# A change to a kernel

A Trainium2 kernel in raw Bass for eight cores. Each change is traced through the code before it is run; then its result is given, and at the end why.

## The inputs

From the reference program:

~~~python
kernel_name = 'mk_decoder_postln_d2_seqx_r8_70b428'
~~~

The reference program's inputs, by name, type and shape, before any split over the cores:

~~~text
x: float32 [8, 256, 128]
ctx_1024: float32 [8, 512, 128]
L0_attn_Wq: float32 [128, 128]
L0_attn_bq: float32 [128]
L0_attn_Wk: float32 [128, 128]
L0_attn_bk: float32 [128]
L0_attn_Wv: float32 [128, 128]
L0_attn_bv: float32 [128]
L0_attn_Wo: float32 [128, 128]
L0_attn_norm_w: float32 [8]
L0_xattn_Wq: float32 [128, 128]
L0_xattn_bq: float32 [128]
L0_xattn_Wk: float32 [128, 128]
L0_xattn_bk: float32 [128]
L0_xattn_Wv: float32 [128, 128]
L0_xattn_bv: float32 [128]
L0_xattn_Wo: float32 [128, 128]
L0_xattn_bo: float32 [128]
L0_ffn_w1: float32 [512, 128]
L0_ffn_conv_w: float32 [512, 1, 3]
L0_ffn_conv_b: float32 [512]
L0_ffn_w2: float32 [128, 512]
L1_attn_wq: float32 [128, 128]
L1_attn_wk: float32 [128, 128]
L1_attn_wv: float32 [128, 128]
L1_attn_wgq: float32 [128, 64]
L1_attn_wgk: float32 [128, 64]
L1_attn_wgv: float32 [128, 64]
L1_attn_r_out_w: float32 [64, 128]
L1_attn_gate_local_w: float32 [16, 8]
L1_attn_gate_remote_w: float32 [16, 8]
L1_attn_w_out: float32 [128, 128]
L1_xattn_ln_g: float32 [128]
L1_xattn_ln_b: float32 [128]
L1_xattn_cln_g: float32 [128]
L1_xattn_cln_b: float32 [128]
L1_xattn_Wq: float32 [128, 1024]
L1_xattn_Wkv: float32 [128, 128]
L1_xattn_Wo: float32 [1024, 128]
L1_xattn_Wff1: float32 [128, 1024]
L1_xattn_Wff2: float32 [512, 128]
L1_ffn_up: float32 [8, 256, 128]
L1_ffn_gate: float32 [8, 256, 128]
L1_ffn_down: float32 [8, 128, 256]
L1_ffn_router: float32 [8, 128]
L1_ffn_w_up_s: float32 [256, 128]
L1_ffn_w_gate_s: float32 [256, 128]
L1_ffn_w_down_s: float32 [128, 256]
~~~

## The kernel

This version passes the check below. Parts that the changes do not touch are left out, as marked.

~~~python
from contextlib import ExitStack
import numpy as np
import concourse.bass as bass
from concourse import mybir
F32 = mybir.dt.float32
F16 = mybir.dt.float16
BF16 = mybir.dt.bfloat16
ALU = mybir.AluOpType
ACT = mybir.ActivationFunctionType
AX = mybir.AxisListType
NCORES, S, D, SC = 8, 256, 128, 512
P = 128
NT = S // P
NK = SC // P
NH, DH = 16, 8
NG, HG = 4, 4
ROWS = P // HG
ONE_ROW = 3 * DH
HID = 512
NLH, NL = 8, 64
LCH = S // NL
WIN = 32
XH, XD = 16, 64
NP = XH // 2
FFC = HID // P
NE, EH = 8, 256
EPS = 1e-5
RMS_EPS = float(np.finfo(np.float32).eps)
LIFT = 2.0 ** 8
LEAST = 1e-18
ROUND = 1.5 * 2.0 ** 23
NEG = -1e30
KEYS = (0, S, P + WIN)
UNITS = (NG, 2 * NG)
LAYER = sum(UNITS)
LATENT_BANK = (7, 0)
RING = 6
LAG = (3, 3, 3, 2, 3, 5)
CAUSAL_LAG = (1, 2)
PER_GROUP = (1, 2)
def unit(L, t, i):
    g, kt = (i, 0) if t == 0 else (i // 2, i % 2 if L < 2 else 1 - i % 2)
    return LAYER * L + UNITS[0] * t + i, g, kt, WIN if (L, t, kt) == (2, 1, 0) else P
ON_POOL = (10, 170)
def on_pool(t, i):
    return ON_POOL[t] >> i & 1 == 1
def on_diagonal(t, i):
    return t == 0 or i % 2 == 1
SINGLE_PS = {name: n + 1 for n, name in enumerate(("kc", "rmsT", "v1", "wsum", "cnT", "xk", "xv", "g", "rt", "us"))}
CAUSAL_COUNT, causal_made = {}, [0, 0]
for t_ in range(2):
    for i_ in range(UNITS[t_]):
        if on_diagonal(t_, i_):
            causal_made[on_pool(t_, i_)] += 1
            CAUSAL_COUNT[t_, i_] = causal_made[on_pool(t_, i_)]
HEAD_STEP = HG * ROWS + DH
FILL = {
    'start': 10, ('qkv', 1): 1, ('stacks', 0): 28, ('stacks', 1): 1, (0, 0, 0): 49, (0, 0, 1): 8, (0, 0, 5): 8, (1, 0, 4): 2,
    (1, 0, 5): 2, (1, 1, 5): 12, (1, 1, 6): 12, (1, 1, 7): 24, (1, 1, 8): 24, (1, 1, 9): 12, (1, 1, 10): 12, (2, 1, 4): 12,
    (2, 1, 5): 2, (2, 1, 6): 1, (2, 1, 7): 2, (2, 1, 8): 10, (2, 1, 9): 8, (2, 1, 10): 4, ('ffn', 2): 27, 'hidden': 1,
    ('window', 0): 43, ('window', 4): 11, ('to_wide', 0): 8, ('to_wide', 1): 4, ('to_wide', 2): 34, 'norm': 34,
}
AT_00 = (0, 2, 3, 4)
AT_01 = (2, 2, 5, 5, 6, 6, 7, 1, 1, 2, 3, 4, 8, 8, 10)
AT_10 = (0, 1, 3, 4, 5, 5, 6, 6)
AT_11 = (0, 3, 4, 9, 0, 1, 3, 9)
AT_20 = (0, 1, 1, 2, 4, 5)
AT_21 = (0, 1, 4, 4, 4, 5, 8, 8, 12)
def units_before(L, t):
    return LAYER * L + UNITS[0] * t
def groups_before(L, t):
    return NG * (NT * (L - 1) + t)
def tile(t):
    return slice(t * P, t * P + P)
def spans(columns):
    at, n = {}, 0
    for name, width in columns:
        at[name] = (n, n + width)
        n += width
    return at, n
W_LOADS = (
    [("qkv0", 384), ("o0", 128)],
    [("k1", 128), ("v1", 128), ("q1", 128), ("o1", 128), ("cols", 6)],
    [("q2", 128), ("k2", 128), ("v2", 128), ("gq", 64), ("gk", 64), ("gv", 64), ("rout", 128), ("o2", 128)],
    [("xk", 128), ("xv", 64), ("xq", XH * P), ("xo", XH * XD), ("ff1", 2 * HID), ("ff2", HID)],
    [("router", NE), ("ugs", 2 * EH), ("downs", 2 * D), ("ug", NE * 2 * EH), ("down", 2 * NE * D)],
)
W_COLS = [c for load in W_LOADS for c in load]
W_AT, W_ALL = spans(W_COLS)
R_LOADS = ([("b0", 384), ("nw", DH), ("nws", DH)], [("bv1", 128), ("bo1", 128), ("cb", HID), ("gates", 256)])
R_COLS = [c for load in R_LOADS for c in load]
R_AT, R_ALL = spans(R_COLS)
C_COLS = [("cos", NT * DH), ("sin", NT * DH), ("head", HG), ("one", 1),
          ("latm", NLH), ("idx", NE), ("tri", P)]
C_AT, C_ALL = spans(C_COLS)
def decoder_program(nc, x, ctx, w, w12, rows, convrows, cst, out):
    with ExitStack() as st:
        def sb(name, shape, dt=F32):
            return st.enter_context(nc.sbuf_tensor(name, shape, dt))
        class Signals(dict):
            def __missing__(self, name):
                self[name] = st.enter_context(nc.semaphore(name))
                return self[name]
        sig = Signals()
        class Steps:
            def __init__(self, default):
                self.default, self.count, self.last = default, {}, None
            def __call__(self, name=None):
                name = name or self.default
                self.count[name] = self.count.get(name, 0) + 1
                self.last = name
                return sig[name], 1
            def latest(self):
                return sig[self.last], self.count[self.last]
        area = [sb(f"AREA{n}", [P, width]) for n, width in enumerate((4096, 4096, 3072, 3072, 2048))]
        def view(n, lo, shape, dt=F32):
            size = int(np.prod(shape))
            a = area[n][:, lo:lo + (size if dt is F32 else size // 2)]
            a = a if dt is F32 else a.bitcast(dt)
            names = "abc"[:len(shape)]
            return a if len(shape) == 1 else a.rearrange(f"p ({' '.join(names)}) -> p {' '.join(names)}", **dict(zip(names, shape)))
        W = sb("W", [P, W_ALL])
        R = sb("R", [P, R_ALL])
        CST = sb("CST", [P, C_ALL])
        RAW12 = view(0, 0, [2 * HID])
        CONV = view(0, 2 * HID, [3, HID])
        WC = sb("WC", [P, 3, HID])
        W2Q = sb("W2Q", [P, HID // P, D], BF16)
        TERN = view(0, 5 * HID, [2, HID])
        wsum = sb("wsum", [P, 2])
        wcl = sb("wcl", [P, 4])
        ident = sb("ident", [P, P])
        ident16 = sb("ident16", [P, P], F16)
        identb = sb("identb", [P, P], BF16)
        ones = sb("ones", [P, P])
        powm = sb("powm", [P, 64])
        masks = sb("masks", [P, 2, 3, 256], BF16)
        maskl = sb("maskl", [P, NT, 512], BF16)
        cosw = sb("cosw", [P, NT, DH])
        sinw = sb("sinw", [P, NT, DH])
        WG = sb("WG", [P, 2 * NH])
        GPROD = sb("GPROD", [P, 2, D])
        def weight(name):
            a, b = W_AT[name]
            return W[:, a:b]
        def row(name):
            a, b = R_AT[name]
            return R[:, a:b]
        def const(name):
            a, b = C_AT[name]
            return CST[:, a:b]
        def column(n):
            a = W_AT["cols"][0]
            return W[:, a + n:a + n + 1]
        XIN = sb("XIN", [P, NT, D])
        CTX = sb("CTX", [P, NK, D])
        CN = sb("CN", [P, NK, D])
        X = sb("X", [P, NT, D])
        Y = sb("Y", [P, NT, D])
        XN = sb("XN", [P, NT, D])
        XT = sb("XT", [P, S])
        ZT = sb("ZT", [P, S])
        XNT = sb("XNT", [P, S])
        CTXT = sb("CTXT", [P, S])
        CNT = sb("CNT", [P, SC])
        XST = sb("XST", [P, S + 2])
        QK = view(1, 0 * 512, [NT, 2 * D])
        QR = view(1, 1 * 512, [NT, 2 * D])
        SQ = view(1, 2 * 512, [NT, 2 * D])
        QS = view(2, 0, [NT, 2 * D])
        ROT = view(1, 3 * 512, [NT, 2 * D])
        QE = view(1, 2048, [NT, NH, ROWS], F16)
        KE = view(1, 2560, [NT, NH, ROWS], F16)
        Q0 = view(1, 3072, [NG, S], F16)
        K0 = view(1, 3584, [NG, S], F16)
        QT = sb("QT", [P, NG, S], F16)
        HL = sb("HL", [P, 2, 2, S], F16)
        SEL = sb("SEL", [P, 2, 2, NG * P], F16)
        KS = sb("KS", [P, NG, S], F16)
        K4 = [sb("K4", [P, HG, NG, S], F16), view(4, 0, [HG, NG, S], F16)]
        V0 = sb("V0", [P, NT, D])
        VP = [sb(f"VP_{n}", [P, NT, NG * HEAD_STEP]) for n in range(2)]
        VP = VP + VP[0:1]
        ONE8 = sb("ONE8", [P, NG * (ROWS + DH)])
        REC = sb("REC", [P, S])
        RMST = sb("RMST", [P, S])
        RMSQ = sb("RMSQ", [P, NT, P])
        NMP = sb("NMP", [P, NT, NG, P], F16)
        PN = view(3, 0, [RING, 512])
        TH = view(2, 1 * 1024, [NT, HID])
        U = view(2, 2 * 1024, [NT, HID])
        HQ = sb("HQ", [P, NT, HID], BF16)
        HT = sb("HT", [P, NT, HID], BF16)
        XP = sb("XP", [P, 2 * NL])
        GQT = sb("GQT", [64, S])
        GKBD = sb("GKBD", [64, NLH * NL])
        VBD = sb("VBD", [P, 4, 18])
        LP = view(2, 0, [NT, 512])
        LPT = view(2, 1024, [NT, 512])
        REM = sb("REM", [P, NT, 64])
        REMT = sb("REMT", [64, S])
        WGT = sb("WGT", [P, 2, P])
        GATE = sb("GATE", [P, 2, S])
        REMG = sb("REMG", [P, S])
        KHL = sb("KHL", [P, SC], F16)
        KHX = sb("KHX", [P, SC], F16)
        V65 = sb("V65", [P, 2, NK, XD + 1], F16)
        QHI = view(1, 0, [NP, 2 * S], F16)
        QX = view(1, 2048, [NP, 2 * S], F16)
        NMW = sb("NMW", [P, NP, 4], F16)
        PX = view(0, 0, [2, NK, 512])
        OX = sb("OX", [P, 2, NT, 2, XD])
        OT = view(2, 0, [NP, S])
        FTH = view(3, 2048, [FFC, S])
        FF = view(2, 2048, [FFC, S])
        OHB = sb("OHB", [P, NT, NE], BF16)
        XM = view(3, 0, [NE, S])
        HS = view(4, 0 * 512, [2, S])
        THS = view(4, 1 * 512, [2, S])
        HM = view(4, 2 * 512, [2, S])
        THM = view(4, 3 * 512, [2, S])
        HME = view(0, 0, [2, NE, S])
        warm_up = sb("warm_up", [P, 1])
        LN_LIFT = sb("LN_LIFT", [P, 1])
        SM = sb("SM", [P, 512])
        PS = st.enter_context(nc.psum_tensor("PS", [P, 8, 512], F32))
        def bank(k, lo=0, n=512):
            return PS[:, k, lo:lo + n]
        def sm(a, n):
            return SM[:, a:a + n]
        STATS, MV, VAR, VAR2, RSTD, RSTD2 = 0, 36, 48, 54, 486, 492
        SSUM, RMS2, QMAX = 64, 128, 416
        AMAX, INV, SCALE, DESCALE = 192, 194, 196, 198
        LMAX, LREC = 232, 248
        XREC, LOGMAX, ONEHOT, FIRST = 336, 344, 352, 368
        PAD = 400
        CTX_BLOCK = NT
        FIRST_MAXIMA = (0, 2, 1, 3)
        QUERIES, KEYS_ = range(2)
        KEY_QUERY, QUERY_KEY0, QUERY_KEY1 = range(3)
        def halves(a, part):
            return a.bitcast(BF16)[:, 1::2] if part == 0 else a.bitcast(F16)[:, 0::2]
        block = st.enter_context(nc.Block())
        @block.sync
        def _(sp):
            def load_w(n):
                a, b = W_AT[W_LOADS[n][0][0]][0], W_AT[W_LOADS[n][-1][0]][1]
                sp.dma_start(W[:, a:b], w[:, a:b]).then_inc(sig[f"w_in{n}"], 16)
            def load_rows(n):
                a, b = R_AT[R_LOADS[n][0][0]][0], R_AT[R_LOADS[n][-1][0]][1]
                sp.dma_start(R[:, a:b], rows[:, a:b].to_broadcast([P, b - a])).then_inc(sig[f"rows_in{n}"], 16)
            sp.dma_start(XIN[:], x).then_inc(sig["x_in"], 16)
            load_w(0)
            sp.dma_start(CST[:], cst).then_inc(sig["cst_in"], 16)
            load_rows(0)
            sp.dma_start(CTX[:], ctx).then_inc(sig["ctx_in"], 16)
            load_w(1)
            sp.dma_start(RAW12[:], w12).then_inc(sig["w12_in"], 16)
            load_rows(1)
            sp.dma_start(CONV.rearrange("p k n -> p (k n)"), convrows.to_broadcast([P, 3 * HID])).then_inc(sig["conv_in"], 16)
            for n in (2, 3, 4):
                load_w(n)
            for t in range(NT):
                sp.wait_ge(sig["out"], t + 1)
                sp.dma_start(out[:, t, :], X[:, t, :]).then_inc(sig["stored"], 16)
            sp.wait_ge(sig["stored"], 16 * NT)
        @block.tensor
        def _(pe):
# ... lines 269 to 271 left out
            def single(name):
                done_once[0] += 1
                assert SINGLE_PS[name] == done_once[0]
                return sig["single_ps"], 1
            def nothing():
                pass
            def transpose_tiles(src, k, name, ready, counts):
                for t in range(NT):
                    pe.wait_ge(sig[ready], counts[t])
                    ins = tr(bank(k, t * P, P), src[:, t, :], ident[:])
                ins.then_inc(sig[name], 1)
            def transpose_tile(src, t, name, ready, n):
                pe.wait_ge(sig[ready], n)
                tr(bank(t, 0, P), src[:, t, :], ident[:]).then_inc(sig[name], 1)
            def stack(k, n, t):
                for g in range(NG):
                    for part in range(2):
                        ins = mm(bank(k, g * P, P), SEL[:, n, part, g * P:g * P + P], HL[:, part, n, tile(t)], start=part == 0, stop=part == 1)
                return ins
            scored = [0]
            def keep_warm(place, k=None):
                n = scored[0]
                if FILL.get(place) and k is None and n >= 2:
                    pe.wait_ge(sig["p"], n - 1)
                for _ in range(FILL.get(place, 0)):
                    mm(bank(4 + n % 2 if k is None else k, 0, P), identb[:], identb[:], start=True, stop=True)
# ... lines 298 to 314 left out
            def shift_rows(L, t, g):
                pe.wait_ge(sig["max"], units_before(L - 1, t) + (g + 1) * PER_GROUP[t])
                if g:
                    pe.wait_ge(sig["qs"], groups_before(L, t) + g)
                elif L == 2:
                    pe.wait_ge(sig["v2"], t + 1)
                    pe.wait_ge(sig["gate"], t + 1)
                    if t:
                        pe.wait_ge(sig["gqT"], 1)
                tr(bank(t).bitcast(F16)[:, 0:P], NMP[:, t, g, :], ident16[:]).then_inc(sig["nmT_ps"], 1)
# ... lines 325 to 367 left out
            def square_scales():
                pe.wait_ge(sig["rms"], 1)
                pe.wait_ge(sig["qkT"], 2)
                for t in range(NT):
                    ins = tr(bank(0, t * P, P), RMSQ[:, t, :], ident[:])
                ins.then_inc(*single("rmsT"))
            def ahead(L, t, g):
                if g + 1 < NG:
                    maxima(L, t, g + 1)
                if g < NG:
                    shift_rows(L, t, g)
            def lead(L, t):
                return [lambda: maxima(L, t, 0), lambda: ahead(L, t, 0)]
            def attention(L, t, side=(), at=()):
                for i in range(UNITS[t] + LAG[2 * L + t]):
                    keep_warm((L, t, i))
                    if i < UNITS[t]:
                        if L and i % PER_GROUP[t] == 0:
                            ahead(L, t, i // PER_GROUP[t] + 1)
                        scores(L, t, i)
                    if i >= LAG[2 * L + t]:
                        weigh(L, t, i - LAG[2 * L + t])
                    for step in [s for s, a in zip(side, at) if a == i]:
                        step()
            def out_project(L, t):
                o, w_ = bank(t, P, P), weight(("o0", "o1", "o2")[L])
                if L == 2:
                    pe.wait_ge(sig["remg"], 1)
                    mm(o, REMG[:, tile(t)], w_, start=True, stop=False)
                pe.wait_ge(sig["zT"], 2 * L + t + 1)
                mm(o, ZT[:, tile(t)], w_, start=L < 2, stop=True).then_inc(sig["o_ps"], 1)
            def x_transpose(t, ready, n):
                transpose_tile(X, t, "xT_ps", ready, t + 1)
            def queries1(t):
                pe.wait_ge(sig["xT"], 2 + t + 1)
                mm(bank(t, P, P), weight("q1"), XT[:, tile(t)], start=True, stop=True).then_inc(sig["qc_ps"], 1)
            def query_stack(t):
                pe.wait_ge(sig["qc"], t + 1)
                stack(6 + t, QUERIES, t).then_inc(sig["q_ps"], 1)
            def maxima(L, t, g):
                for u in range(g * PER_GROUP[t], (g + 1) * PER_GROUP[t]):
                    maxima_scores(L, t, u)
            def to_second(t):
                return [nothing, lambda: out_project(0, t), lambda: x_transpose(t, "x1", 0),
                        lambda: queries1(t), lambda: query_stack(t)]
            def to_ffn(t):
                return [nothing, lambda: out_project(1, t), lambda: transpose_tile(Y, t, "xsT_ps", "xs", t + 1)]
            def hidden_bias(t):
                pe.wait_ge(sig["max"], LAYER)
                mm(bank(2 + t), ones[0:1, :], row("cb")[0:1, :], start=True, stop=False)
            def hidden_tap(t, k):
                pe.wait_ge(sig["xsT"], 2 if (t, k) == (0, 2) or t else 1)
                pe.wait_ge(sig["wc"], k + 1)
                ins = mm(bank(2 + t), XST[:, t * P + k:t * P + k + P], WC[:, k, :], start=False, stop=k == 2)
                if k == 2:
                    ins.then_inc(sig["h_ps"], 1)
# ... lines 424 to 429 left out
            for t in range(NT):
                keep_warm(("qkv", t))
                pe.wait_ge(sig["xT"], t + 1)
                mm(bank(2 + t, 0, 384), XT[:, tile(t)], weight("qkv0"), start=True, stop=True).then_inc(sig["qkv_ps"], 1)
            transpose_tiles(CTX, 6, "cT_ps", "ctx_in", (16, 16))
            def stacks(t):
                keep_warm(("stacks", t))
                pe.wait_ge(sig["ident"], 2)
                pe.wait_ge(sig["qe" if t == 0 else "qe_pool"], 1)
                for n, e in enumerate((QE, KE)):
                    for g in range(NG):
                        ins = tr(bank(t).bitcast(F16)[:, (n * NG + g) * P:(n * NG + g) * P + P], e[:, t, HG * g:HG * g + HG, :], ident16[:])
                ins.then_inc(sig["qkT_ps"], 1)
            def keys1():
                pe.wait_ge(sig["cT"], 1)
                pe.wait_ge(sig["w_in1"], 16)
                pe.wait_ge(sig["qkv_used"], 1)
                mm(bank(2, 0, S), weight("k1"), CTXT[:], start=True, stop=True).then_inc(*single("kc"))
            def key_stack(t):
                pe.wait_ge(sig["kc"], 1)
                pe.wait_ge(sig["qkv_used"], t + 1)
                pe.wait_ge(sig["sel"], 1)
                stack(2 + t, KEYS_, t).then_inc(sig["k_ps"], 1)
            def values1():
                pe.wait_ge(sig["qkT"], 4)
                for t in range(NT):
                    ins = mm(bank(1, t * P, P), CTXT[:, tile(t)], weight("v1"), start=True, stop=True)
                ins.then_inc(*single("v1"))
            def weight_sums():
                pe.wait_ge(sig["wabs"], 1)
                pe.wait_ge(sig["v1"], 1)
                mm(bank(1, 0, 2), ones[:], wsum[:], start=True, stop=True).then_inc(*single("wsum"))
            stacks(0)
            attention(0, 0, [nothing, lambda: stacks(1), keys1, square_scales], AT_00)
            attention(0, 1, [lambda: key_stack(0), lambda: key_stack(1), nothing, values1, nothing, nothing, weight_sums] + to_second(0) + lead(1, 0) + to_second(1)[:1], AT_01)
            attention(1, 0, to_second(1)[1:] + lead(1, 1) + to_ffn(0)[:1], AT_10)
            attention(1, 1, [nothing, nothing] + to_ffn(0)[1:] + [nothing] * 3 + [lambda: hidden_bias(0)], AT_11)
            for n, step in enumerate(to_ffn(1)):
                keep_warm(("ffn", n))
                step()
                if n == 1:
                    hidden_bias(1)
                    hidden_tap(0, 0)
                    hidden_tap(0, 1)
            keep_warm("hidden")
            hidden_tap(0, 2)
            for k in range(3):
# ... lines 477 to 499 left out
            def queries_keys2(t):
                pe.wait_ge(sig["xT"], 4 + t + 1)
                pe.wait_ge(sig["w_in2"], 16)
                mm(bank(t, P, P), weight("q2"), XT[:, tile(t)], start=True, stop=True)
                mm(bank(t, 2 * P, P), weight("k2"), XT[:, tile(t)], start=True, stop=True).then_inc(sig["qc_ps"], 1)
            def stacks2(t):
                pe.wait_ge(sig["qc"], 2 + t + 1)
                pe.wait_ge(sig["xkv"], 1)
                stack(t, QUERIES, t).then_inc(sig["q_ps"], 1)
                stack(6 + t, KEYS_, t).then_inc(sig["k_ps"], 1)
            def values2(t):
                pe.wait_ge(sig["wg"], 1)
                pe.wait_ge(sig["q"], 2 + t + 1)
                mm(bank(t, 0, P), XT[:, tile(t)], weight("v2"), start=True, stop=True)
                for a in range(2):
                    ins = mm(bank(t, P + a * P, P), WGT[:, a, :], XT[:, tile(t)], start=True, stop=True)
                ins.then_inc(sig["v2_ps"], 1)
            def latent_stacks():
                pe.wait_ge(sig["xp"], 1)
                pe.wait_ge(sig["v2"], 2)
                pe.wait_ge(sig["gate"], 2)
                mm(PS[0:64, 1, 0:S], weight("gq"), XT[:], start=True, stop=True)
                mm(PS[0:64, 1, S:S + NL], weight("gk"), XP[:, 0:NL], start=True, stop=True)
                mm(PS[:, 1, S + NL:S + 2 * NL], XP[:], weight("gv"), start=True, stop=True).then_inc(*single("g"))
            def latent_scores(t):
                pe.wait_ge(sig["gqT"], 1)
                pe.wait_ge(sig["latent_set"], 1)
                if t == 0:
                    pe.wait_ge(sig["k4_2"], 2)
                else:
                    pe.wait_ge(sig["qs"], groups_before(2, 0) + NG)
                mm(bank(LATENT_BANK[t]), identb[:], maskl[:, t, :], start=True, stop=False)
                mm(bank(LATENT_BANK[t]), GQT[:, tile(t)], GKBD[:], start=False, stop=True).then_inc(sig["ls_ps"], 1)
            def latent_transpose(t):
                pe.wait_ge(sig["lp"], t + 1)
                for c in range(4):
                    ins = tr(bank(LATENT_BANK[t], c * P, P), LP[:, t, c * P:c * P + P], ident[:])
                ins.then_inc(sig["lpT_ps"], 1)
            def latent_weigh(t):
                pe.wait_ge(sig["lpT"], t + 1)
                for c in range(4):
                    ins = mm(bank(LATENT_BANK[t], c * 18, 18), LPT[:, t, c * P:c * P + P], VBD[:, c, :], start=True, stop=True)
                ins.then_inc(sig["rem_ps"], 1)
            def latent_back(t):
                pe.wait_ge(sig["rem"], t + 1)
                tr(PS[0:64, LATENT_BANK[t], 0:P], REM[:, t, :], ident[:]).then_inc(sig["remT_ps"], 1)
            def latent_out():
                pe.wait_ge(sig["remT"], NT)
                mm(bank(LATENT_BANK[1], 0, S), weight("rout")[0:64, :], REMT[:], start=True, stop=True).then_inc(sig["rem2_ps"], 1)
            def latents():
                return [lambda f=f: [f(t) for t in range(NT)] for f in (latent_scores, latent_transpose, latent_weigh, latent_back)] + [latent_out]
            def to_wide(t):
                return [nothing, lambda: out_project(2, t),
                        lambda: transpose_tile(XN, t, "xnT_ps", "xn", t + 1)]
            for n, step in enumerate([lambda: x_transpose(0, "x3", 2), lambda: queries_keys2(0), lambda: x_transpose(1, "x3", 2),
                                      lambda: stacks2(0), lambda: values2(0)] + lead(2, 0)):
                keep_warm(("window", n))
                step()
            attention(2, 0, [lambda: queries_keys2(1), lambda: stacks2(1), lambda: values2(1), latent_stacks] + lead(2, 1), AT_20)
            attention(2, 1, latents() + [nothing] + to_wide(0), AT_21)
            def first_wide_q(t):
                pe.wait_ge(sig["xnT"], t + 1)
                if t:
                    pe.wait_ge(sig["ql0"], 1)
                for n in range(2):
                    ins = mm(bank(0, n * S + t * P, P), weight("xq")[:, n * P:n * P + P], XNT[:, tile(t)], start=True, stop=True)
                ins.then_inc(sig["xq0_ps"], 1)
            def wide_q(c):
                pe.wait_ge(sig["ql"], c)
                for n in range(2):
                    h = 2 * c + n
                    ins = mm(bank(0, n * S, S), weight("xq")[:, h * P:h * P + P], XNT[:], start=True, stop=True)
                ins.then_inc(sig["xq_ps"], 1)
            def wide_max(c, m):
                n = 4 * c + (m if c else FIRST_MAXIMA.index(m))
                if n < 2:
                    pe.wait_ge(sig["qh0"], 1)
                else:
                    pe.wait_ge(sig["qh"], c + 1)
                    pe.wait_ge(sig["xmax"], n - 1)
                mm(bank(1 + n % 2 if n else 3), QHI[:, c, m * P:m * P + P], KHL[:], start=True, stop=True).then_inc(sig["xmx_ps"], 1)
            def wide_row(c):
                pe.wait_ge(sig["xmax"], 4 * c + 4)
                if c >= 3:
                    pe.wait_ge(sig["oT"], c - 2)
                for m in range(4):
                    ins = mm(PS[0:1, 6, m * P:m * P + P], NMW[:, c, m:m + 1], ident16[:], start=True, stop=True)
                ins.then_inc(sig["row_ps"], 1)
            def wide_scores(c, kt):
                n = NK * c + kt
                if kt == 0:
                    pe.wait_ge(sig["row"], c + 1)
                    pe.wait_ge(sig["ql"], c + 1)
                if n >= 2:
                    pe.wait_ge(sig["px"], n - 1)
                o = bank(3 + n % 2)
                mm(o, KHL[:, kt * P:kt * P + P], QHI[:, c, :], start=True, stop=False)
                mm(o, KHX[:, kt * P:kt * P + P], QX[:, c, :], start=False, stop=True).then_inc(sig["sx_ps"], 1)
# ... lines 598 to 613 left out
            def wide_out_transpose(c):
                pe.wait_ge(sig["ox"], c + 1)
                pe.wait_ge(sig["row"], min(c + 3, NP))
                for t in range(NT):
                    ins = tr(bank(6, t * P, P), OX[:, c % 2, t], ident[:])
                ins.then_inc(sig["oT_ps"], 1)
            def wide_out(c):
                pe.wait_ge(sig["oT"], c + 1)
                for t in range(NT):
                    mm(bank(7, t * P, P), OT[:, c, t * P:t * P + P], weight("xo")[:, c * P:c * P + P],
                       start=c == 0 and t == 0, stop=False, skip_group_check=True)
            def wide_ff(i):
                if i == 0:
                    pe.wait_ge(sig["ql"], NP)
                else:
                    pe.wait_ge(sig["ff"], i)
                mm(bank(0, 0, S), weight("ff1")[:, i * P:i * P + P], XNT[:], start=True, stop=True)
                mm(bank(0, S, S), weight("ff1")[:, HID + i * P:HID + i * P + P], XNT[:], start=True, stop=True).then_inc(sig["ff_ps"], 1)
            def wide_ff_out(i):
                pe.wait_ge(sig["ff"], i + 1)
                for t in range(NT):
                    mm(bank(7, t * P, P), FF[:, i, t * P:t * P + P], weight("ff2")[:, i * P:i * P + P],
                       start=False, stop=False, skip_group_check=True)
            first_wide_q(0)
            for n, step in enumerate(to_wide(1)):
                keep_warm(("to_wide", n))
                step()
                if n < 2:
# ... lines 642 to 683 left out
            pe.wait_ge(sig["px"], NP * NK)
            keep_warm("norm", 4)
            transpose_tiles(X, 0, "xT_ps", "x5", (1, 2))
            pe.wait_ge(sig["xT"], 7)
# ... lines 688 to 725 left out
        def _(act):
            f = nc.scalar.activation
            did = Steps("act_step")
            def nothing():
                pass
            def copy_xT(n, t=None):
                act.wait_ge(sig["xT_ps"], n)
                if t is None:
                    f(XT[:], bank(0, 0, S), ACT.Copy).then_inc(*did("xT"))
                else:
                    f(XT[:, tile(t)], bank(t, 0, P), ACT.Copy).then_inc(*did("xT"))
            def weights(L, t, i):
                n, g, kt, nq = unit(L, t, i)
                func, scale, bias = (ACT.Exp, float(DH) ** -0.5, LN_LIFT[:]) if L else (ACT.Square, LIFT / DH, 0.0)
                act.wait_ge(sig["st_ps"], n + 1)
                if n >= RING:
                    act.wait_ge(sig["pv_ps"], n - RING + 1)
                f(PN[:, n % RING, 0:HG * nq], bank(4 + n % 2, 0, HG * nq), func, scale=scale, bias=bias).then_inc(*did("p"))
            def attention(L, t, side=(), at=()):
                for i in range(UNITS[t] + LAG[2 * L + t]):
                    if i < UNITS[t]:
                        weights(L, t, i)
                    for step in [s for s, a in zip(side, at) if a == i]:
                        step()
            def high_queries1(t):
                act.wait_ge(sig["qc_ps"], t + 1)
                f(HL[:, 0, QUERIES, tile(t)], bank(t, P, P), ACT.Identity, bias=column(5)).then_inc(*did("qc_hi"))
            def copy_queries(k, n, t):
                act.wait_ge(sig["q_ps"], n)
                f(QT[:, :, tile(t)], bank(k).rearrange("p (g n) -> p g n", g=NG), ACT.Copy).then_inc(*did("q"))
            def to_second(t):
                return [nothing, nothing, lambda: copy_xT(2 + t + 1, t), lambda: high_queries1(t),
                        lambda: copy_queries(6 + t, t + 1, t)]
            def copy_xsT(t):
                act.wait_ge(sig["xsT_ps"], t + 1)
                f(XST[:, 1 + t * P:1 + t * P + P], bank(t, 0, P), ACT.Copy).then_inc(*did("xsT"))
            def to_ffn(t):
                return [nothing, nothing, lambda: copy_xsT(t)]
# ... lines 764 to 767 left out
            def high_queries(t):
                act.wait_ge(sig["roped" if t == 0 else "roped_pool"], 1)
                for n, (e, parts) in enumerate(((KE, slice(0, 2)), (QE, slice(0, 3, 2)))):
                    f(e[:, t].rearrange("p h (a e) -> p h a e", e=DH)[:, :, parts, :],
                      QR[:, t, (1 - n) * D:(2 - n) * D].rearrange("p (h e) -> p h e", e=DH).unsqueeze(2).to_broadcast([P, NH, 2, DH]),
                      ACT.Copy).then_inc(*did("qkhi"))
            def squares(t):
                act.wait_ge(sig["qk"], t + 1)
                f(SQ[:, t, :], QK[:, t, :], ACT.Square).then_inc(*did("sq"))
            def stacks(t):
                act.wait_ge(sig["qkT_ps"], t + 1)
                for n, dst in ((1, K0), (0, Q0)):
                    f(dst[:, :, tile(t)], bank(t).bitcast(F16)[:, n * 512:n * 512 + 512].rearrange("p (g n) -> p g n", g=NG),
                      ACT.Copy).then_inc(*did("qkT"))
            def high_keys():
                act.wait_ge(sig["single_ps"], SINGLE_PS["kc"])
                f(HL[:, 0, KEYS_, :], bank(2, 0, S), ACT.Identity, bias=column(4)).then_inc(*did("kc_hi"))
            def copy_keys(t):
                act.wait_ge(sig["k_ps"], t + 1)
                f(KS[:, :, tile(t)], bank(2 + t).rearrange("p (g n) -> p g n", g=NG), ACT.Identity, bias=const("one")).then_inc(*did("ks"))
            def square_scales():
                act.wait_ge(sig["single_ps"], SINGLE_PS["rmsT"])
                f(RMST[:], bank(0, 0, S), ACT.Copy).then_inc(*did("rmsT"))
            high_queries(0)
            act.wait_ge(sig["cT_ps"], 1)
            f(CTXT[:], bank(6, 0, S), ACT.Copy).then_inc(*did("cT"))
            stacks(0)
            squares(0)
            squares(1)
            attention(0, 0, [lambda: high_queries(1), lambda: stacks(1), high_keys, square_scales], AT_00)
            attention(0, 1, [lambda: copy_keys(0), lambda: copy_keys(1), nothing, nothing, nothing, nothing, nothing] + to_second(0) + [nothing, nothing] + to_second(1)[:1], AT_01)
            attention(1, 0, to_second(1)[1:] + [nothing, nothing] + to_ffn(0)[:1], AT_10)
            attention(1, 1, [nothing, nothing] + to_ffn(0)[1:], AT_11)
            for step in to_ffn(1):
# ... lines 802 to 813 left out
            def high_parts2(t):
                act.wait_ge(sig["qc_ps"], 2 + t + 1)
                f(HL[:, 0, :, tile(t)], bank(t, P, 2 * P).rearrange("p (a n) -> p a n", a=2), ACT.Copy).then_inc(*did("qc_hi"))
            def gates2(t):
                act.wait_ge(sig["v2"], t + 1)
                f(GATE[:, :, tile(t)], bank(t, P, 2 * P).rearrange("p (a n) -> p a n", a=2), ACT.Tanh, scale=0.5).then_inc(*did("gate"))
            def latent_exp(t):
                act.wait_ge(sig["ls"], t + 1)
                f(LP[:, t], LP[:, t], ACT.Exp, scale=float(DH) ** -0.5).then_inc(*did("lp"))
            def latent_copy(t):
                act.wait_ge(sig["lpT_ps"], t + 1)
                f(LPT[:, t], bank(LATENT_BANK[t]), ACT.Copy).then_inc(*did("lpT"))
            def latent_back(t):
                act.wait_ge(sig["remT_ps"], t + 1)
                f(REMT[:, tile(t)], PS[0:64, LATENT_BANK[t], 0:P], ACT.Copy).then_inc(*did("remT"))
            def latents():
                return [lambda f=f: [f(t) for t in range(NT)] for f in (latent_exp, latent_copy)] + [
                    nothing, lambda: [latent_back(t) for t in range(NT)], nothing]
            def normed(t):
                act.wait_ge(sig["xnT_ps"], t + 1)
                f(XNT[:, tile(t)], bank(t, 0, P), ACT.Identity, scale=column(0), bias=column(1)).then_inc(*did("xnT"))
            def to_wide(t):
                return [nothing, nothing, lambda: normed(t)]
            def latent_queries():
                act.wait_ge(sig["latkv"], 1)
                f(GQT[:], PS[0:64, 1, 0:S], ACT.Copy).then_inc(*did("gqT"))
# ... lines 840 to 844 left out
            attention(2, 0, [lambda: high_parts2(1), lambda: copy_queries(1, 4, 1), lambda: gates2(1), latent_queries], AT_20)
            attention(2, 1, latents() + [nothing] + to_wide(0), AT_21)
            def first_wide_high(t):
                act.wait_ge(sig["xq0_ps"], t + 1)
                half = [a.rearrange("p (h n) -> p h n", h=2)[:, :, tile(t)] for a in (QHI[:, 0, :], bank(0))]
                f(half[0], half[1], ACT.Copy).then_inc(*did("qh" if t else "qh0"))
            act.wait_ge(sig["pool_set"], 4)
            first_wide_high(0)
            for step in to_wide(1):
                step()
            first_wide_high(1)
            def wide_high(c):
                act.wait_ge(sig["xq_ps"], c)
                f(QHI[:, c, :], bank(0), ACT.Copy).then_inc(*did("qh"))
            def wide_row(c):
                act.wait_ge(sig["row_ps"], c + 1)
                f(QX[0:1, c, :], PS[0:1, 6, :], ACT.Copy).then_inc(*did("row"))
            def wide_exp(c, kt):
                act.wait_ge(sig["sx_ps"], NK * c + kt + 1)
                if c >= 2 and kt == 0:
                    act.wait_ge(sig["pvx_ps"], c - 1)
                f(PX[:, c % 2, kt, :], bank(3 + (NK * c + kt) % 2), ACT.Exp, scale=float(XD) ** -0.5, bias=LN_LIFT[:]).then_inc(*did("px"))
            def wide_oT(c):
                act.wait_ge(sig["oT_ps"], c + 1)
                f(OT[:, c, :], bank(6, 0, S), ACT.Copy).then_inc(*did("oT"))
            def wide_tanh(i):
                act.wait_ge(sig["ff_ps"], i + 1)
                f(FTH[:, i, :], bank(0, S, S), ACT.Tanh, scale=0.5).then_inc(*did("fth"))
# ... lines 873 to 894 left out
        def _(pool):
            g_ = nc.gpsimd
            did = Steps("pool_step")
            def settle():
                pool.wait_ge(*did.latest())
# ... lines 900 to 909 left out
            def inverse_root(width, b=0, again=False):
                pool.wait_ge(sig["var"], did.count.get("rstd", 0) + 1)
                if again:
                    g_.tensor_tensor(sm(RSTD2 + b, width), sm(VAR2 + b, width), powm[:, 0:width], ALU.pow).then_inc(*did("rstd2"))
                g_.tensor_tensor(sm(RSTD + b, width), sm(VAR + b, width), powm[:, 0:width], ALU.pow).then_inc(*did("rstd"))
            def causal(t, i):
                n = unit(0, t, i)[0]
                a3 = PN[:, n % RING, :].rearrange("p (j n) -> p j n", j=HG)
                pool.wait_ge(sig["p"], n + 1)
                g_.affine_select(out=a3, in_=a3, compare_op=ALU.is_ge, fill=0.0, base=0, pattern=[[0, HG], [1, P]],
                                 channel_multiplier=-1).then_inc(*did("causal_pool"))
            def attention(L, t, side=(), at=()):
                for i in range(UNITS[t] + LAG[2 * L + t]):
                    if L == 0 and i < UNITS[t] and on_pool(t, i):
                        causal(t, i)
                    for step in [s for s, a in zip(side, at) if a == i]:
                        step()
            def nothing():
                pass
            def to_next(t):
                return [nothing, lambda: inverse_root(1, t)]
# ... lines 931 to 988 left out
            def ternary(n):
# ... lines 990 to 997 left out
                else:
                    g_.tensor_scalar(W2Q[:].rearrange("p c n -> p (c n)"), t, -1.0, None, ALU.max).then_inc(*did("w2q"))
            attention(1, 0, to_next(1)[1:] + [nothing] * 5 + [lambda: ternary(0)], AT_10)
            def conv_weights(k):
                settle()
                pool.wait_ge(sig["conv_in"], 16)
                g_.tensor_tensor(WC[:, k, :], TERN[:, 0, :], CONV[:, k, :], ALU.mult).then_inc(*did("wc"))
# ... lines 1005 to 1022 left out
        def _(dve):
            v = nc.vector
            did = Steps("dve_step")
            def settle():
                dve.wait_ge(*did.latest())
# ... lines 1028 to 1041 left out
            def norm_apply(dst, src, tiles, n, name, root=None):
                dve.wait_ge(sig["rstd" if root is None else "rstd2"], n)
                for t in tiles:
                    v.tensor_scalar(dst[:, t, :], src[:, t, :], sm(MV + 2 * t, 1), sm((RSTD if root is None else root) + t, 1), ALU.subtract, ALU.mult).then_inc(*did(name))
                settle()
# ... lines 1047 to 1060 left out
            def head_stacks(L, t, src):
                for j in range(HG):
                    v.tensor_scalar(K4[L % 2][:, j, :, tile(t)], src[:, :, tile(t)], const("head")[:, j:j + 1], None, ALU.mult).then_inc(
                        *did(f"k4_{L}" if j == HG - 1 else None))
            def causal(t, i):
                n = unit(0, t, i)[0]
                a3 = PN[:, n % RING, :].rearrange("p (j n) -> p j n", j=HG)
                dve.wait_ge(sig["p"], n + 1)
                v.tensor_tensor(a3, a3, const("tri").unsqueeze(1).to_broadcast([P, HG, P]), ALU.mult).then_inc(*did("causal"))
            def ahead(L, t, g):
                if g + 1 < NG:
                    maxima(L, t, g + 1)
                if g < NG:
                    shift(L, t, g)
            def lead(L, t):
                return [lambda: maxima(L, t, 0), lambda: ahead(L, t, 0)]
            def attention(L, t, side=(), at=()):
                for i in range(UNITS[t] + LAG[2 * L + t]):
                    if L and i < UNITS[t] and i % PER_GROUP[t] == 0:
                        ahead(L, t, i // PER_GROUP[t] + 1)
                    n = i - CAUSAL_LAG[t]
                    if L == 0 and 0 <= n < UNITS[t] and on_diagonal(t, n) and not on_pool(t, n):
                        causal(t, n)
                    for step in [s for s, a in zip(side, at) if a == i]:
                        step()
            def maxima(L, t, g):
                for u in range(g * PER_GROUP[t], (g + 1) * PER_GROUP[t]):
                    m = LAYER * (L - 1) + UNITS[0] * t + u
                    dve.wait_ge(sig["mx_ps"], m + 1)
                    rows_ = NMP[:, 0, u, ONE_ROW::ROWS] if t == 0 else NMP[:, 1, u // 2, ONE_ROW + u % 2 * 2 * ROWS:ONE_ROW + (u % 2 * 2 + 1) * ROWS + 1:ROWS]
                    nh, nk = (HG, P) if t == 0 else (2, KEYS[L])
                    v.tensor_reduce(rows_, bank(2 + m % 2, 0, nh * nk).rearrange("p (j n) -> p j n", j=nh), AX.X, ALU.max,
                                    negate=True).then_inc(*did("max"))
            def shift(L, t, g):
                dve.wait_ge(sig["nmT_ps"], groups_before(L, t) + g + 1)
                q = QT[:, g, tile(t)]
                v.tensor_tensor(q, q, bank(t).bitcast(F16)[:, 0:P], ALU.add).then_inc(*did("qs"))
            def weighed(L, t):
                dve.wait_ge(sig["pv_ps"], units_before(L, t) + UNITS[t])
                if L:
                    v.reciprocal(REC[:, tile(t)], bank(6 + t, P, P)).then_inc(*did())
                    settle()
            def value_places(L, t):
                return VP[L][:, t, :].rearrange("p (g c) -> p g c", c=HEAD_STEP)[:, :, 0:HG * ROWS].rearrange(
                    "p g (j c) -> p g j c", c=ROWS)[:, :, :, 0:DH]
            def by_head(a):
                return a.rearrange("p (g j e) -> p g j e", j=HG, e=DH)
            def nothing():
                pass
# ... lines 1110 to 1138 left out
            def raw_values(t):
                v.tensor_tensor(V0[:, t], bank(2 + t, 2 * D, D), row("b0")[:, 2 * D:3 * D], ALU.add).then_inc(*did("qkv_used"))
# ... lines 1141 to 1156 left out
            def first_stacks(t):
                dve.wait_ge(sig["qkT"], 2 * t + 1)
                head_stacks(0, t, K0)
# ... lines 1160 to 1181 left out
            def low_keys():
                dve.wait_ge(sig["kc_hi"], 1)
                v.scalar_tensor_tensor(out=HL[:, 1, KEYS_, :], in0=bank(2, 0, S), scalar=column(4), in1=HL[:, 0, KEYS_, :],
                                       op0=ALU.add, op1=ALU.subtract).then_inc(*did("kc"))
            def raw_values1():
                dve.wait_ge(sig["single_ps"], SINGLE_PS["v1"])
                dve.wait_ge(sig["rows_in1"], 16)
                dve.wait_ge(sig["vp_set"], 2)
                for t in range(NT):
                    v.tensor_tensor(value_places(1, t), by_head(bank(1, t * P, P)), by_head(row("bv1")), ALU.add).then_inc(*did("v1" if t else None))
            def weight_sums():
                dve.wait_ge(sig["w12_in"], 16)
                for n in range(2):
                    v.tensor_reduce(wsum[:, n:n + 1], RAW12[:, n * HID:(n + 1) * HID], AX.X, ALU.add,
                                    apply_absolute_value=True).then_inc(*did("wabs" if n else None))
            def weight_scales():
                dve.wait_ge(sig["single_ps"], SINGLE_PS["wsum"])
                v.tensor_scalar(wcl[:, 0:2], bank(1, 0, 2), 1.0 / (D * HID), 1e-5, ALU.mult, ALU.max).then_inc(*did())
                settle()
                v.reciprocal(wcl[:, 2:4], wcl[:, 0:2]).then_inc(*did("wcl"))
                settle()
            def first_out(t):
                weighed(0, t)
                dve.wait_ge(sig["rmsT"], 1)
                v.tensor_tensor(ZT[:, tile(t)], bank(6 + t, 0, P), RMST[:, tile(t)], ALU.mult).then_inc(*did("zT"))
            def low_queries1(t):
                dve.wait_ge(sig["qc_hi"], t + 1)
                v.scalar_tensor_tensor(out=HL[:, 1, QUERIES, tile(t)], in0=bank(t, P, P), scalar=column(5), in1=HL[:, 0, QUERIES, tile(t)],
                                       op0=ALU.add, op1=ALU.subtract).then_inc(*did("qc"))
            def to_second(t):
                return [lambda: first_out(t), lambda: residual(0, t), lambda: norm_apply(X, Y, (t,), norms[0, t], "x1"),
                        lambda: low_queries1(t), nothing]
            def second_stacks():
                dve.wait_ge(sig["ks"], 2)
                for j in range(HG):
                    v.tensor_scalar(K4[1][:, j], KS[:], const("head")[:, j:j + 1], None, ALU.mult).then_inc(*did("k4_1" if j == HG - 1 else None))
# ... lines 1218 to 1227 left out
            def second_out(t):
                weighed(1, t)
                v.tensor_tensor(ZT[:, tile(t)], bank(6 + t, 0, P), REC[:, tile(t)], ALU.mult).then_inc(*did("zT"))
            def scales(t, least, back):
                col = [sm(c + t, 1) for c in (AMAX, INV, SCALE)]
                v.tensor_scalar(col[0], col[0], least, None, ALU.max).then_inc(*did())
                settle()
                v.reciprocal(col[1], col[0]).then_inc(*did())
                back()
                settle()
                v.tensor_scalar(col[2], col[1], 127.0, None, ALU.mult).then_inc(*did())
                settle()
            def quantised(t):
                norm_apply(X, Y, (t,), norms[1, t], "x2")
                v.tensor_reduce(sm(AMAX + t, 1), X[:, t, :], AX.X, ALU.max, apply_absolute_value=True).then_inc(*did())
                settle()
                scales(t, 1e-5, lambda: v.tensor_scalar(sm(DESCALE + t, 1), sm(AMAX + t, 1), 1.0 / 127.0, None, ALU.mult).then_inc(*did()))
                v.tensor_scalar(Y[:, t, :], X[:, t, :], sm(SCALE + t, 1), ROUND, ALU.mult, ALU.add).then_inc(*did())
                settle()
                v.tensor_scalar(Y[:, t, :], Y[:, t, :], -ROUND, sm(DESCALE + t, 1), ALU.add, ALU.mult).then_inc(*did("xs"))
            def to_ffn(t):
                return [lambda: second_out(t), lambda: residual(1, t), lambda: quantised(t)]
            attention(1, 0, to_second(1)[1:] + lead(1, 1) + to_ffn(0)[:1], AT_10)
            attention(1, 1, [nothing, nothing] + to_ffn(0)[1:], AT_11)
            n_ctx = norm_stats(CTX, range(NK), CTX_BLOCK)
# ... lines 1253 to 1280 left out
            def wide_keys():
                dve.wait_ge(sig["khi"], 1)
                dve.wait_ge(sig["wide_set"], 1)
                v.tensor_tensor(KHL[64:128, :], PS[64:128, 7, :], KHX[64:128, :], ALU.subtract).then_inc(*did())
            def wide_values():
                dve.wait_ge(sig["single_ps"], SINGLE_PS["xv"])
                vps = bank(6, 0, NK * XD).rearrange("p (k d) -> p k d", k=NK)
                v.tensor_copy(V65[:, 0, :, 0:XD], vps).then_inc(*did())
                settle()
                v.tensor_tensor(V65[:, 1, :, 0:XD], vps, V65[:, 0, :, 0:XD], ALU.subtract).then_inc(*did("xkv"))
# ... lines 1291 to 1301 left out
            def chunk_sums(t):
                dve.wait_ge(sig["xT"], 4 + t + 1)
                a = slice(t * NL // 2, (t + 1) * NL // 2)
                v.tensor_reduce(XP[:, a], XT[:, tile(t)].rearrange("p (n a) -> p n a", a=LCH), AX.X, ALU.add).then_inc(*did())
                if t:
                    settle()
                    v.tensor_copy(XP[:, NL:2 * NL], XP[:, 0:NL]).then_inc(*did("xp"))
            def low_parts2(t):
                dve.wait_ge(sig["qc_hi"], 2 + t + 1)
                v.tensor_tensor(HL[:, 1, :, tile(t)], bank(t, P, 2 * P).rearrange("p (a n) -> p a n", a=2), HL[:, 0, :, tile(t)],
                                ALU.subtract).then_inc(*did("qc"))
            def keys2(t):
                dve.wait_ge(sig["k_ps"], 2 + t + 1)
                v.tensor_scalar(KS[:, :, tile(t)], bank(6 + t).rearrange("p (g n) -> p g n", g=NG), const("one"), None, ALU.add).then_inc(*did())
                settle()
                head_stacks(2, t, KS)
            def values2(t):
                dve.wait_ge(sig["v2_ps"], t + 1)
                v.tensor_copy(value_places(2, t), by_head(bank(t, 0, P))).then_inc(*did("v2"))
            def latent_stacks():
                dve.wait_ge(sig["single_ps"], SINGLE_PS["g"])
                dve.wait_ge(sig["latent_set"], 1)
                for a in range(2):
                    r = slice(64 * a, 64 * a + 64)
                    vals = PS[r, 1, S + NL:S + 2 * NL].rearrange("p (c b e) -> p c b e", c=4, b=2)[:, :, a, :]
                    v.tensor_scalar(VBD[r, :, 9 * a:9 * a + 8], vals, 1.0 / LCH, None, ALU.mult).then_inc(*did())
                v.tensor_tensor(GKBD[:].rearrange("p (h n) -> p h n", h=NLH), PS[0:64, 1, S:S + NL].unsqueeze(1).to_broadcast([64, NLH, NL]),
                                const("latm")[0:64, :].unsqueeze(2).to_broadcast([64, NLH, NL]), ALU.mult).then_inc(*did("latkv"))
            def latent_less_max(t):
                dve.wait_ge(sig["ls_ps"], t + 1)
                lsc = bank(LATENT_BANK[t]).rearrange("p (h n) -> p h n", n=NL)
                v.tensor_reduce(sm(LMAX + 8 * t, 8), lsc, AX.X, ALU.max).then_inc(*did())
                settle()
                v.tensor_tensor(LP[:, t].rearrange("p (h n) -> p h n", n=NL), lsc, sm(LMAX + 8 * t, 8).unsqueeze(2).to_broadcast([P, NLH, NL]),
                                ALU.subtract).then_inc(*did("ls"))
            def latent_norm(t):
                dve.wait_ge(sig["rem_ps"], t + 1)
                rsrc = bank(LATENT_BANK[t], 0, 72).rearrange("p (a e) -> p a e", e=9)
                rec = sm(LREC + 8 * t, 8)
                v.reciprocal(rec, rsrc[:, :, 8]).then_inc(*did())
                settle()
                v.tensor_tensor(REM[:, t].rearrange("p (a e) -> p a e", e=8), rsrc[:, :, 0:8], rec.unsqueeze(2).to_broadcast([P, NLH, 8]),
                                ALU.mult).then_inc(*did("rem"))
            def latents():
                return [lambda: [latent_less_max(t) for t in range(NT)], nothing, lambda: [latent_norm(t) for t in range(NT)], nothing, nothing]
            def remote():
                dve.wait_ge(sig["gate"], NT)
                v.tensor_scalar(GATE[:], GATE[:], 1.0, 0.5, ALU.add, ALU.mult).then_inc(*did())
                settle()
                dve.wait_ge(sig["rem2_ps"], 1)
                v.tensor_tensor(REMG[:], bank(LATENT_BANK[1], 0, S), GATE[:, 1, :], ALU.mult).then_inc(*did("remg"))
            def third_out(t):
                weighed(2, t)
                v.tensor_tensor(REC[:, tile(t)], REC[:, tile(t)], GATE[:, 0, tile(t)], ALU.mult).then_inc(*did())
                settle()
                v.tensor_tensor(ZT[:, tile(t)], bank(6 + t, 0, P), REC[:, tile(t)], ALU.mult).then_inc(*did("zT"))
            def second_norm(t):
                norm_apply(XN, Y, (t,), t + 1, "xn", RSTD2)
            def to_wide(t):
                return [lambda: third_out(t), lambda: residual(2, t), lambda: second_norm(t)]
            low_parts2(0)
# ... lines 1363 to 1366 left out
            def low_parts_and_sums():
                low_parts2(1)
                chunk_sums(0)
                chunk_sums(1)
            attention(2, 0, [low_parts_and_sums, lambda: keys2(1), lambda: values2(1), latent_stacks] + lead(2, 1), AT_20)
            attention(2, 1, latents() + [remote] + to_wide(0), AT_21)
            def first_wide_low(t):
                dve.wait_ge(sig["qh" if t else "qh0"], 1)
                low, ps, high = (a.rearrange("p (h n) -> p h n", h=2)[:, :, tile(t)] for a in (QX[64:128, 0, :], PS[64:128, 0, :], QHI[64:128, 0, :]))
                v.tensor_tensor(low, ps, high, ALU.subtract).then_inc(*did("ql" if t else "ql0"))
            def wide_low(c):
                dve.wait_ge(sig["qh"], c + 1)
                v.tensor_tensor(QX[64:128, c, :], PS[64:128, 0, :], QHI[64:128, c, :], ALU.subtract).then_inc(*did("ql"))
            def wide_max(c, m):
                n = 4 * c + (m if c else FIRST_MAXIMA.index(m))
                dve.wait_ge(sig["xmx_ps"], n + 1)
                v.tensor_reduce(NMW[:, c, m:m + 1], bank(1 + n % 2 if n else 3), AX.X, ALU.max, negate=True).then_inc(*did("xmax"))
            def wide_low_weights(c):
                dve.wait_ge(sig["px"], NK * c + 2)
                a = PX[:, c % 2].rearrange("p k n -> p (k n)")[:, 0:1024]
                v.tensor_tensor(halves(a, 1), a, halves(a, 0), ALU.subtract).then_inc(*did("xlo"))
# ... lines 1388 to 1397 left out
            def wide_ff(i):
                dve.wait_ge(sig["fth"], i + 1)
                v.scalar_tensor_tensor(out=FTH[:, i, :], in0=FTH[:, i, :], scalar=1.0, in1=bank(0, S, S), op0=ALU.add, op1=ALU.mult).then_inc(*did())
                settle()
                v.scalar_tensor_tensor(out=FF[:, i, :], in0=FTH[:, i, :], scalar=0.5, in1=bank(0, 0, S), op0=ALU.mult, op1=ALU.mult).then_inc(*did("ff"))
            steps = to_wide(1)
            steps[0]()
            first_wide_low(0)
# ... lines 1406 to 1477 left out
def kernel(**inputs):
# ... lines 1479 to 1481 left out
    def chunks(a):
        return a.reshape(-1, P, a.shape[1]).transpose(1, 0, 2).reshape(P, -1)
    def cat(*a):
        return np.concatenate(a, axis=1)
    def by_row_tile(a):
        return a.reshape(NG, HG, DH, -1).transpose(1, 0, 2, 3).reshape(D, -1)
# ... lines 1488 to 1533 left out
    ins = {k: nc.dram_tensor(f"in_{k}", a.shape, mybir.dt.from_np(a.dtype), kind="ExternalInput").ap() for k, a in per_core[0].items()}
    o = nc.dram_tensor("out_x", (P, NT, D), F32, kind="ExternalOutput").ap()
# ... lines 1536 to 1540 left out
~~~

## The check

Each version is built for the chip and then run in the instruction-level simulator with its race detector on. The run must end, and the outputs must be finite and agree with the reference within bounds. A version can fail by a data race, a semaphore race, a deadlock, NaN or inf, wrong values, a read of memory that it has not written, or a refusal by the build. The simulator fills memory that was never written with NaN and refuses most reads of bytes that still belong to an earlier tile.

## Change 1, to the kernel above

~~~diff
--- before.py
+++ after.py
@@ -35,7 +35,7 @@
 LAYER = sum(UNITS)
 LATENT_BANK = (7, 0)
 RING = 6
-LAG = (3, 3, 3, 2, 3, 5)
+LAG = (3, 3, 2, 2, 2, 5)
 CAUSAL_LAG = (1, 2)
 PER_GROUP = (1, 2)
 def unit(L, t, i):
@@ -55,14 +55,13 @@
             CAUSAL_COUNT[t_, i_] = causal_made[on_pool(t_, i_)]
 HEAD_STEP = HG * ROWS + DH
 FILL = {
-    'start': 10, ('qkv', 1): 1, ('stacks', 0): 28, ('stacks', 1): 1, (0, 0, 0): 49, (0, 0, 1): 8, (0, 0, 5): 8, (1, 0, 4): 2,
-    (1, 0, 5): 2, (1, 1, 5): 12, (1, 1, 6): 12, (1, 1, 7): 24, (1, 1, 8): 24, (1, 1, 9): 12, (1, 1, 10): 12, (2, 1, 4): 12,
-    (2, 1, 5): 2, (2, 1, 6): 1, (2, 1, 7): 2, (2, 1, 8): 10, (2, 1, 9): 8, (2, 1, 10): 4, ('ffn', 2): 27, 'hidden': 1,
-    ('window', 0): 43, ('window', 4): 11, ('to_wide', 0): 8, ('to_wide', 1): 4, ('to_wide', 2): 34, 'norm': 34,
+    'start': 10, ('qkv', 1): 1, ('stacks', 0): 28, ('stacks', 1): 1, (0, 0, 0): 49, (0, 0, 1): 8, (0, 0, 5): 8,
+    ('ffn', 2): 27, 'hidden': 1, ('window', 0): 43, ('window', 4): 11, ('to_wide', 0): 8, ('to_wide', 1): 4, ('to_wide', 2): 34,
+    'norm': 34,
 }
 AT_00 = (0, 2, 3, 4)
 AT_01 = (2, 2, 5, 5, 6, 6, 7, 1, 1, 2, 3, 4, 8, 8, 10)
-AT_10 = (0, 1, 3, 4, 5, 5, 6, 6)
+AT_10 = (0, 1, 2, 3, 4, 4, 5, 5)
 AT_11 = (0, 3, 4, 9, 0, 1, 3, 9)
 AT_20 = (0, 1, 1, 2, 4, 5)
 AT_21 = (0, 1, 4, 4, 4, 5, 8, 8, 12)
~~~

### Trace

1. The diff by hunk.
 - `LAG` is indexed by `2*L+t`: (1,0) goes from 3 to 2 and (2,0) from 3 to 2. It sets the trip count on PE, ACT, DVE and Pool, and PE's delay from `scores` to `weigh` (pv bank 6, ring `PN`).
 - `FILL` drops every (1,0,\*), (1,1,\*) and (2,1,\*) key: dummy matmuls into bank `4+n%2` and the wait `sig["p"], n - 1`.
 - `AT_10` becomes (0,1,2,3,4,4,5,5): side steps of attention(1,0) on all four engines (banks 1, 7, 2/3, 6).

2. Could a side step fall off a shortened loop? Both attention(1,0) and attention(2,0) now run `range(4+2)`, i = 0..5.
 - `AT_10` ends at 5. PE, ACT, DVE and Pool each pass seven items, so zip uses 0,1,2,3,4,4,5. Pool's `ternary(0)` runs at 5.
 - `AT_20` is (0,1,1,2,4,5), so the second `lead(2,1)` item runs on trip 5. Nothing is lost.

3. PE order in attention(1,0) by hand; units are n = 12..15.
 - i=0: ahead(1), scores 12, `out_project(0,1)`. i=1: ahead(2), scores 13, `x_transpose(1)`.
 - i=2: ahead(3), scores 14, weigh 12, `queries1(1)`. i=3: scores 15, weigh 13, `query_stack(1)`.
 - i=4: weigh 14, both `lead(1,1)` items. i=5: weigh 15.
 - ACT: w12; w13, `copy_xT`; w14, `high_queries1(1)`; w15, `copy_queries(7,2,1)`.
 - DVE has the old linear order, because ahead(4) does nothing: shift(3), `low_queries1`, lead, `second_out(0)`.

4. Can this order deadlock? `queries1` waits xT >= 4, which ACT gives on trip 1. `high_queries1` waits qc_ps >= 2 from PE trip 2, behind weigh 12, whose weights ACT made on trip 0. `query_stack` waits qc >= 2 from DVE, which waits qc_hi >= 2, issued by ACT before w15. `copy_queries` needs q_ps >= 2, behind scores 15 and weigh 13, both fed by earlier ACT trips. w14's ring wait is pv_ps >= 14-6+1 = 9, a layer 0 unit. `second_out(0)` waits pv_ps >= 12+4 = 16, reached at PE trip 5. Every edge points back.

5. Bank 1: does the earlier `queries1` overwrite a pending read? Residual's read of `bank(1, P, P)` precedes x1, which `x_transpose` waits on; ACT's read of the transpose precedes xT >= 4. The next writer, `shift_rows(1,1,0)`, follows `query_stack`, whose `pe.wait_ge(sig["qc"], t + 1)` comes after both the high and low reads. That closes bank 1.

6. Bank 6: is weigh 12, one trip earlier, too early for the reader of the query stack in bank 6? ACT's `copy_queries(6,1,0)` precedes w12 on its FIFO, and w12's result is what weigh consumes. DVE's `first_out(0)` read was settled through zT before `out_project(0,0)`. `query_stack(1)` writes bank 7, whose reader `first_out(1)` was waited on through zT by `out_project(0,1)`. VP[1] was filled before `weight_sums`, which waits `sig["v1"]`. Closed as far as the printed lines reach; weigh, scores and maxima_scores are left out.

7. attention(2,0): weigh 24 now precedes `latent_stacks` at i=2. Are the values ready? `shift_rows` for L=2, g=0 waits `sig["v2"], t + 1`, and t=0 units use key tile 0 only. Bank 6 held the key stack read by `keys2(0)` before its K4 output, which `scores` consumes; DVE's `values2(0)` increment of v2 is waited on as well. weigh 24 needs w24, ACT trip 0, so `latent_stacks` is not held up.
 - weigh 27 at i=5 needs w27, after ACT's `latent_queries`; that waits latkv, then single_ps "g" from PE i=2. `lead(2,1)` at 4 and 5 waits gqT, given by ACT trip 2. No cycle. `third_out(0)` still waits pv_ps >= 28.

8. Did a removed fill carry an order? The fills wrote only banks 4/5 and the wait sat on `p`. attention(0,1) has no FILL keys and uses the same `scores` and `weigh`, so their own waits cannot come from `keep_warm`. `first_wide_q` onward keeps its fills, and banks 3/4 there come after the last weigh. The dropped matmuls left bits only in banks that `scores` rewrites, as the unfilled units do. The (1,1,10) key was already beyond the loop of ten trips.

9. Semaphore counts: `did` increments stay on the same engines and in the same numbers; only ACT's w15 and high_queries1 swap, on separate semaphores p and qc_hi. No wait can be met by another increment.

10. Forecast: nothing found fails. The riskiest access is the earlier weigh into bank 6 in layer 2, closed by the v2 wait in `shift_rows` and the K4 dependence of scores. The remaining doubt is the omitted bodies of scores, weigh and maxima_scores. A pass is expected.

Verdict before the run: it passes the check (chance of passing: 93 in 100).

### Result

The version passed the check. It also gave the right result on a Trainium2 chip.

## Why change 1 passed

A near version read memory that it had not written, or went out of bounds:

~~~text
RuntimeError: Attempt to read data for sbuf tensor AREA0 (id: 6) accessed memory that's uninitialized
~~~

From that version to this one:

~~~diff
--- before.py
+++ after.py
@@ -62,5 +62,5 @@
 AT_00 = (0, 2, 3, 4)
 AT_01 = (2, 2, 5, 5, 6, 6, 7, 1, 1, 2, 3, 4, 8, 8, 10)
-AT_10 = (0, 1, 3, 4, 5, 5, 6, 6)
+AT_10 = (0, 1, 2, 3, 4, 4, 5, 5)
 AT_11 = (0, 3, 4, 9, 0, 1, 3, 9)
 AT_20 = (0, 1, 1, 2, 4, 5)
~~~

The change cuts `LAG` for (1,0) from 3 to 2, so `attention(1, 0, ...)` runs `range(UNITS[t] + LAG[2 * L + t])`, that is 4+2 trips, i = 0 to 5. Side steps are issued only by `for step in [s for s, a in zip(side, at) if a == i]`, so an entry of 6 is silently dropped; that rule is in the code. Each engine passes seven items. `AT_10 = (0, 1, 2, 3, 4, 4, 5, 5)` puts the seventh on trip 5, the last.

The near version kept `AT_10 = (0, 1, 3, 4, 5, 5, 6, 6)` beside the shorter loop, so its seventh items never ran. On Pool that item is `lambda: ternary(0)`. `TERN` is `view(0, 5 * HID, [2, HID])`, part of AREA0, and `conv_weights` multiplies `TERN[:, 0, :]`. The message names uninitialized AREA0. It does not name the reader, so that pair is likely, and the body of `ternary` is partly left out.

On DVE the lost item is `second_out(0)`, so its `zT` increment would also be missing; where that alone would end was not run.

With the old `LAG` of 3 the loop had seven trips, and 6 was a valid index.

The trace in hindsight. The forecast was right. Step 2 decided it: the loop runs i = 0 to 5, seven items are passed on each engine, and `zip` places them at 0,1,2,3,4,4,5, so `ternary(0)` on Pool runs at 5. Step 10 ranked the earlier weigh in layer 2 as the riskiest access, while the near version's run shows the danger at the place step 2 had closed. Steps 6, 7 and 8 rested partly on the left-out `scores`, `weigh` and `maxima_scores`, and step 5 on the left-out `residual`; the result settles those doubts for this program in the simulator, and the chip run gave the right output.

To carry over. When a loop of this kernel is shortened through `LAG`, compare the largest used entry of its `AT_` tuple with the last trip on every engine, because the `zip` filter drops a later step without an error.
